# A change to a kernel

A Trainium2 kernel in raw Bass. Each change is traced through the code before it is run; then its result is given, and at the end why.

## The inputs

The reference program's inputs, by name, type and shape:

~~~text
L0_attn_x: float32 [1, 2048, 128]
L0_attn_Wq: float32 [16, 128, 64]
L0_attn_Wk: float32 [16, 128, 64]
L0_attn_Wv: float32 [16, 128, 64]
L0_attn_Wp: float32 [1024, 128]
L0_attn_bp: float32 [128]
L0_attn_rel_table: float32 [33, 16]
L0_ffn_w_gate: float32 [352, 128]
L0_ffn_w_up: float32 [352, 128]
L0_ffn_w_down: float32 [128, 352]
~~~

## The kernel

This version passes the check below. Parts that the changes do not touch are left out, as marked.

~~~python
from contextlib import ExitStack
import concourse.bass as bass
from concourse import mybir
F32 = mybir.dt.float32
F16 = mybir.dt.float16
BF16 = mybir.dt.bfloat16
I32 = mybir.dt.int32
ALU = mybir.AluOpType
ACT = mybir.ActivationFunctionType
AX = mybir.AxisListType
RMAX = bass.bass_isa.ReduceOp.max
P = 128
T = 2048
C = 128
H = 16
D = 64
I = 352
BLOCK = 16
MAX_REL = 16
NT = T // P
NC4 = T // 512
NCH = T // 256
BAND = P + MAX_REL
VW = 2 * D + 2
BIG = 2.0 ** 100
EPS = 1e-5
GROUPS = []
for _c in range(NCH):
    _tiles = [(j, 256) for j in range(2 * _c + 1)] + [(2 * _c + 1, 128)]
    for _a in range(0, len(_tiles), 4):
        GROUPS.append((_c, [(j, 256 * n, w) for n, (j, w) in enumerate(_tiles[_a:_a + 4])]))
NG = len(GROUPS)
LAST_GROUP = [max(g for g in range(NG) if GROUPS[g][0] == c) for c in range(NCH)]
def group_columns(g):
    _, tiles = GROUPS[g]
    return tiles[-1][1] + tiles[-1][2]
def band_regions(g):
    c, tiles = GROUPS[g]
    out = []
    for j, col, _ in tiles:
        if j == 2 * c:
            out.append((col, BAND, 0))
        if j == 2 * c + 1:
            out.append((col, P, 0))
        if j == 2 * c - 1:
            out.append((col, MAX_REL, P))
    return out
BANDED = [g for g in range(NG) if band_regions(g)]
N_BAND = sum(len(band_regions(g)) for g in range(NG))
def bands_through(g):
    return sum(len(band_regions(x)) for x in range(g + 1))
def max_items(tiles):
    items = [([(i, 512 * n, 512, 0)], [4 * i + n]) for i in tiles for n in range((i + 1) // 4)]
    items += [([(i, 512 * ((i + 1) // 4), 384, 0)], [4 * i + (i + 1) // 4]) for i in tiles if i % 4 == 2]
    for keys in (256, 128):
        pair = [i for i in tiles if (i + 1) % 4 == keys // P]
        items.append(([(i, 512 * ((i + 1) // 4), keys, keys * n) for n, i in enumerate(pair)],
                      [4 * i + (i + 1) // 4 for i in pair]))
    return items
NM0 = len(max_items(range(NT // 2)))
MAX_ITEMS = max_items(range(NT // 2)) + max_items(range(NT // 2, NT))
NM = len(MAX_ITEMS)
assert NM % 2 == 0
HI_LAG, LO_LAG, LAG = 2, 3, 4
NR = 5
MAX_AT = 2
PEEL = 6
POOL_LO = {g for g in range(NG) if g in (1, 3, 5, 7, 9, 11, 13, 15, 16, 17, 19)}
DVE_HI = {g for g in range(NG) if g in (2, 4, 8, 12, 14, 16, 18)}
def through(g, kind):
    return sum(1 for x in range(g + 1) if x in kind)
ACT_HI = {g for g in range(NG) if g not in DVE_HI}
DVE_LO = {g for g in range(NG) if g not in POOL_LO}
BANK_USES = {1: ("proj", 1, 3), 3: ("mb", 0, 2), 5: ("mb", 0, 3), 9: ("mb", 1, 0), 11: ("mb", 1, 1),
             14: ("proj", 2, 0), 17: ("proj", 2, 1), 19: ("proj", 2, 2)}
ODD_USES = {7: ("tr", 0, 0), 12: ("tr", 0, 1), 16: ("tr", 0, 2)}
EVEN_USES = {4: ("tr", -1, 3)}
ITEMS_AT = []
_n = 0
for _s in range(MAX_AT, MAX_AT + NG):
    _k = 1 if BANK_USES.get(_s % NG, ("",))[0] == "proj" else 2
    ITEMS_AT.append(list(range(_n, _n + _k)))
    _n += _k
assert _n == NM
PRE_ITEMS = ITEMS_AT[NG - MAX_AT][0]
def slot_items(u, heads):
    h, s = divmod(u, NG)
    head = h if s < MAX_AT else h + 1
    return [(head, n) for n in ITEMS_AT[(s - MAX_AT) % NG]] if head < heads else []
FIRST_USES = [("proj", 0, c) for c in range(NC4)] + [("mb", 0, 0), ("mb", 0, 1)] + [("proj", 1, c) for c in range(3)]
_after = {-1: [("proj", 0, 0)], 1: [("proj", 0, 1)], 3: [("proj", 0, 2)], 5: [("proj", 0, 3)], 11: [("bias", 0, 0)]}
for _n in range(PRE_ITEMS):
    _after.setdefault(12 + _n // 2 if _n < NM0 else 17 + 15 * (_n - NM0) // (PRE_ITEMS - NM0), []).append(("max", 0, _n))
for _v, _use in ((19, ("mb", 0, 0)), (21, ("mb", 0, 1)), (24, ("proj", 1, 0)), (27, ("proj", 1, 1)), (30, ("proj", 1, 2))):
    _after.setdefault(_v, []).append(_use)
PREPARATION = []
for _n in range(-1, 2 * NT):
    PREPARATION += ([("v", 0, _n)] if _n >= 0 else []) + _after.get(_n, [])
assert [e for e in PREPARATION if e[0] in ("proj", "mb")] == FIRST_USES
assert sum(e[0] == "max" for e in PREPARATION) == PRE_ITEMS
def bank_use(u, heads=10 ** 9):
    h, s = divmod(u, NG)
    kind, dh, c = {**BANK_USES, **(ODD_USES if h % 2 else EVEN_USES)}.get(s, (None, 0, 0))
    hh = h + dh
    if kind is None or hh < 0 or hh >= heads:
        return None
    return kind, hh, c
def use_before(u, heads):
    u -= 1
    while u >= 0 and not bank_use(u, heads):
        u -= 1
    return bank_use(u, heads) if u >= 0 else FIRST_USES[-1]
def layer_kernel(nc, x, wq, wk, wv, wp, bp, rel_table, w_gate, w_up, w_down, out):
    band_dram = nc.dram_tensor("band_scratch", (2, H, P * (BAND + 1)), F32, kind="Internal").ap()
    with ExitStack() as ctx:
        def sb(name, shape, dt=F32):
            return ctx.enter_context(nc.sbuf_tensor(name, shape, dt))
        def pb(name, cols):
            return ctx.enter_context(nc.psum_tensor(name, [P, cols], F32))
        def sem(name):
            return ctx.enter_context(nc.semaphore(name))
        st = [pb("scoresT0", 1024), pb("scoresT1", 1024)]
        mx = pb("max_scores", 1024)
        ov = pb("out_acc", 512)
        misc = pb("misc", 512)
        xb = sb("x_tokens", [P, NT, C])
        xt = sb("x_channels", [P, T])
        vo = sb("v_then_out", [P, H, NT * VW // 2])
        v16 = vo[:].rearrange("p h n -> p (h n)").bitcast(F16).rearrange("p (h t w) -> p h t w", h=H, w=VW)
        bias_factor = sb("bias_factor", [P, H, BAND])
        bias_max = sb("bias_max", [P, H, BAND], BF16)
        wqk = [sb(f"wqk{p}", [P, P]) for p in range(2)]
        vs = [sb(f"v_head{p}", [P, NT * VW], F16) for p in range(2)]
        t_hi = sb("qk_hi", [P, T], F16)
        t_lo = sb("qk_lo", [P, T], F16)
        ops = sb("score_operands", [P, 8, T], F16)
        ma = [ops[:, p, :] for p in (0, 1)]
        sa = [ops[:, 2 + p, :] for p in (0, 1)]
        mb = [ops[:, 4 + p, :] for p in (0, 1)]
        sc = [ops[:, 6 + p, :] for p in (0, 1)]
        pr = sb("probs", [P, NR, 1024])
        pp = sb("probs_parts", [P, 8, 1024], F16)
        ph = [pp[:, b, :] for b in range(4)]
        pl = [pp[:, 4 + b, :] for b in range(4)]
        on = sb("out_pair", [P, NT, P])
        mxp = sb("max_parts", [P, NT, 4])
        mxt = sb("max_tiles", [P, NT])
        m16 = sb("max16", [P, NT], F16)
        rden = sb("rden", [P, 2])
        id32 = sb("id32", [P, P])
        id16 = sb("id16", [P, P], F16)
        idb = sb("idb", [P, P], BF16)
        mask_t = sb("mask_keys", [P, P], BF16)
        mask_q = sb("mask_queries", [P, BAND], BF16)
        table = sb("table", [P, H])
        pick = sb("pick", [P, 2 * MAX_REL])
        bands = sb("bands", [P, 2 * MAX_REL])
        zeros = sb("zeros", [P, BAND + 1])
        stat = sb("stat", [P, 5])
        big = sb("largest", [P, 5])
        k8 = sb("scales", [P, 12])
        wraw = sb("w_raw", [P, 6 * C + I])
        wgu = sb("w_gate_up_t", [P, 2 * I])
        wd = sb("w_down_t", [P, 3, C])
        wp_sb = sb("wp", [P, H // 2, C])
        bp_sb = sb("bp", [P, C])
        amax = sb("amax", [P, 4 * I // BLOCK])
        qscale = sb("qscale", [P, 4 * I // BLOCK])
        qinv = sb("qinv", [P, 4 * I // BLOCK])
        bn = sb("bn", [P, 4, 6])
        mv = sb("mv", [P, 4, 2])
        ve = sb("variance_eps", [P, 4])
        rstd = sb("rstd", [P, 4])
        xmax, xscale, xinv = (sb(n, [P, 4 * C // BLOCK]) for n in ("x_amax", "x_qscale", "x_qinv"))
        s_q = k8[:, 0:1]
        e_scale = k8[:, 1:2]
        f_scale = k8[:, 2:3]
        s_v = k8[:, 3:4]
        un_v = k8[:, 4:5]
        pf = pr[:].rearrange("p a b -> p (a b)")
        hf = pp[:].rearrange("p a b -> p (a b)").bitcast(F32)
        of = ops[:].rearrange("p a b -> p (a b)").bitcast(F32)
        qa, qb, res, res2, xa = (pf[:, 0:1408], pf[:, 1408:2816], pf[:, 2816:3328], pf[:, 3328:3840], pf[:, 3840:4352])
        xbb = pf[:, 4352:4864]
        hid, hq, xq, yt = hf[:, 0:1408], hf[:, 1408:2816], hf[:, 2816:3328], hf[:, 3328:3840]
        hqt, xqt = of[:, 0:1536], of[:, 1536:2048]
        bands_in = pf[:, 0:H * BAND]
        wq_all, wk_all, wv_sb = (pf[:, H * BAND:H * BAND + H * D], pf[:, H * BAND + H * D:H * BAND + 2 * H * D], hf[:, 0:H * D])
        v_copy = [hf[:, H * D:H * D + 512], hf[:, H * D + 512:H * D + 1024]]
        v_bank = [st[0][:, 0:512], st[0][:, 512:1024], st[1][:, 0:512], st[1][:, 512:1024], ov[:, 0:512]]
        def ot(pair):
            v = vo[:].rearrange("p (q two) n -> p q (two n)", two=2)
            return v[:, bass.ds(pair, 1), 0:T].rearrange("p q n -> p (q n)")
        x_in, w_in, wv_in, t_in, small_in = sem("x_in"), sem("w_in"), sem("wv_in"), sem("t_in"), sem("small_in")
        consts = sem("consts")
        xt_ready, xt_done = sem("xt_ready"), sem("xt_done")
        stat_ready, big_ready, scales_ready = sem("stat_ready"), sem("big_ready"), sem("scales_ready")
        band_ps, band_row, zero_out, band_out, band_in = sem("band_ps"), sem("band_row"), sem("zero_out"), sem("band_out"), sem("band_in")
        bmax_ready, bfac_ready, xbp_ready = sem("bmax_ready"), sem("bfac_ready"), sem("xbp_ready")
        v_ready, v_hi, v_copied, v_lo, v_lo_pool = (sem(n) for n in ("v_ready", "v_hi", "v_copied", "v_lo", "v_lo_pool"))
        wquant, wt_ready, wt_done = sem("wquant"), sem("wt_ready"), sem("wt_done")
        dve = sem("dve_chain")
        w_loaded = [sem("w_loaded0"), sem("w_loaded1")]
        v_loaded = [sem("v_loaded0"), sem("v_loaded1")]
        proj_ready, qk_hi, qk_lo = sem("proj_ready"), sem("qk_hi_done"), sem("qk_lo_done")
        shuf = [sem(f"shuffled{c}") for c in range(2)]
        mx_filled, mx_reduced, m16_ready = sem("mx_filled"), sem("mx_reduced"), sem("m16_ready")
        mxt_ready = sem("mxt_ready")
        mb_ready, mb_done = sem("mb_ready"), sem("mb_done")
        st_ready, exp_done, hi_act, hi_dve = sem("st_ready"), sem("exp_done"), sem("hi_act"), sem("hi_dve")
        band_done, lo_dve, lo_pool = sem("band_done"), sem("lo_dve"), sem("lo_pool")
        pv_done, rden_ready, norm_done = sem("pv_done"), sem("rden_ready"), sem("norm_done")
        tr_ready, tr_done = sem("tr_ready"), sem("tr_done")
        out_sem = sem("out_sem")
        y_ps, y_sb, yt_ps, res_rd, var_rd, std_rd = (sem(n) for n in ("y_ps", "y_sb", "yt_ps", "res_rd", "var_rd", "std_rd"))
# ... lines 216 to 218 left out
        def at(i, h, per, k):
            return i * (2 * per) + (h * per + k)
        def held(eng, value):
            if not isinstance(value, int):
                eng.compute_val(value)
            return value
        def load_w(sp, i, h):
            p = h % 2
            for n, w in enumerate((wq, wk)):
                src = w[bass.ds(i * 2 + h, 1), :, :].rearrange("o c d -> (o c) d")
                sp.dma_start(wqk[p][:, D * n:D * n + D], src).then_inc(w_loaded[p], 16)
        def shuffle(sp, i, h, half):
            p = h % 2
            parts = held(sp, at(i, h, NC4, 2 * half + 2))
            free = held(sp, at(i, h - 1, NG, 0)) if h >= 2 else 0
            cols = slice(1024 * half, 1024 * half + 1024)
            sp.wait_ge(qk_lo, parts)
# ... lines 236 to 240 left out
            for dst, src in ((ma[p][0:D], t_hi[0:D]), (ma[p][D:P], t_hi[0:D]), (sa[p][D:P], t_lo[D:P]),
                             (mb[p][0:D], t_lo[0:D])):
                sp.dma_start(dst[:, cols], src[:, cols]).then_inc(shuf[half], 16)
        def load_v(sp, i, h):
            p = h % 2
            if h >= 2:
                sp.wait_ge(pv_done, at(i, h - 1, NG, 0))
            src = v16[:, bass.ds(i * 2 + h, 1), :, :].rearrange("p o t w -> p (o t w)")
            sp.dma_start(vs[p][:, :], src).then_inc(v_loaded[p], 16)
        def fetch(sp, i, h, more=True):
            shuffle(sp, i, h, 0)
            if more:
                sp.wait_ge(proj_ready, at(i, h - 1, NC4, NC4))
                load_w(sp, i, h + 1)
            shuffle(sp, i, h, 1)
            load_v(sp, i, h)
        def misc_free(pe, i, event):
            kind, h, c = event
            if kind == "proj":
                pe.wait_ge(qk_lo, at(i, h, NC4, c + 1))
            elif kind == "mb":
                pe.wait_ge(mb_done, at(i, h, NC4, c + 1))
            else:
                pe.wait_ge(tr_done, i * NC4 + ((h - 1) // 2 * NC4 + c + 1))
        def project(pe, i, h, c):
            p = h % 2
            pe.wait_ge(w_loaded[p], i * 32 + (h // 2 + 1) * 32)
            pe.matmul(misc[:, 0:512], wqk[p][:], xt[:, 512 * c:512 * c + 512], start=True, stop=True).then_inc(proj_ready, 1)
        def max_fill(pe, i, h, n):
            p = h % 2
            segs, _ = MAX_ITEMS[n]
            pe.wait_ge(shuf[0 if n < NM0 else 1], i * 160 + 80 * (h + 1))
            if h or n >= 2:
                pe.wait_ge(mx_reduced, at(i, h, NM, n - 1))
            bank = mx[:, 512 * (n % 2):512 * (n % 2) + 512]
            for t, key, keys, col in segs:
                end = (t + 1) * P
                own = key <= t * P < key + keys
                beside = not own and key <= t * P - MAX_REL < key + keys
                last = pe.matmul(bank[:, col:col + keys], ma[p][:, t * P:t * P + P], sa[p][:, key:key + keys],
                                 start=True, stop=not (own or beside))
                if own:
                    a = max(key, t * P - MAX_REL) if t else 0
                    b0 = a - (t * P - MAX_REL)
                    last = pe.matmul(bank[:, col + a - key:col + end - key], idb[:],
                                     bias_max[:, bass.ds(i * 2 + h, 1), b0:BAND].rearrange("p o n -> p (o n)"),
                                     start=False, stop=True)
                if beside:
                    a = t * P - MAX_REL
                    last = pe.matmul(bank[:, col + a - key:col + keys], idb[:],
                                     bias_max[:, bass.ds(i * 2 + h, 1), 0:MAX_REL].rearrange("p o n -> p (o n)"),
                                     start=False, stop=True)
            last.then_inc(mx_filled, 1)
        def spread_max(pe, i, h, c):
            pe.wait_ge(m16_ready, at(i, h, 2, c // 2 + 1))
            for n in range(4):
                t = 4 * c + n
                last = pe.matmul(misc[:, P * n:P * n + P], m16[:, t:t + 1].to_broadcast([P, P]), id16[:],
                                 start=True, stop=True)
            last.then_inc(mb_ready, 1)
        def scores(pe, i, h, g):
            p, b = h % 2, g % 2
            c, tiles = GROUPS[g]
            if h or g >= 2:
                pe.wait_ge(exp_done, at(i, h, NG, g - 1))
            pe.wait_ge(mb_done, at(i, h, NC4, c // 2 + 1))
            for j, col, w in tiles:
                q0 = 256 * c + 256 - w
                diagonal = j >= 2 * c
                o = st[b][:, col:col + w]
                keys = slice(j * P, j * P + P)
                pe.matmul(o, sa[p][:, keys], ma[p][:, q0:q0 + w], start=True, stop=False)
                last = pe.matmul(o, sc[p][:, keys], mb[p][:, q0:q0 + w], start=False, stop=not diagonal)
                if diagonal:
                    last = pe.matmul(st[b][:, col:col + P], idb[:], mask_t[:], start=False, stop=True)
            last.then_inc(st_ready, 1)
        def weigh(pe, i, h, g):
            p, b = h % 2, g % 4
            c, tiles = GROUPS[g]
            first = g == 0 or GROUPS[g - 1][0] != c
            if first:
                pe.wait_ge(v_loaded[p], i * 16 + (h // 2 + 1) * 16)
                if h or c:
                    pe.wait_ge(norm_done, at(i, h, NCH, c))
            kind, done = (POOL_LO, lo_pool) if g in POOL_LO else (DVE_LO, lo_dve)
            pe.wait_ge(done, at(i, h, len(kind), through(g, kind)))
            start = first
            for j, col, w in tiles:
                v_hi1 = vs[p][:, j * VW:j * VW + D + 1]
                v_low = vs[p][:, j * VW + D + 1:j * VW + 2 * D + 1]
                for n in range(w // P):
                    a = n + 2 - w // P
                    o = ov[:, a * (D + 1):a * (D + 1) + D + 1]
                    end = j == 2 * c + a
                    pe.matmul(o, ph[b][:, col + P * n:col + P * n + P], v_hi1, start=start, stop=False,
                              skip_group_check=True)
                    start = False
                    pe.matmul(o, pl[b][:, col + P * n:col + P * n + P], v_hi1, start=False, stop=end,
                              skip_group_check=True)
                    last = pe.matmul(o[:, 0:D], ph[b][:, col + P * n:col + P * n + P], v_low, start=False, stop=end,
                                     skip_group_check=True)
            last.then_inc(pv_done, 1)
        def turn_out(pe, i, h, c):
            pe.wait_ge(norm_done, at(i, h, NCH, 2 * c + 2))
            for n in range(4):
                last = pe.transpose(misc[:, P * n:P * n + P], on[:, 4 * c + n, :], id32[:])
            last.then_inc(tr_ready, 1)
        def qk_high(act, i, h, c):
            act.wait_ge(proj_ready, at(i, h, NC4, c + 1))
            if h:
                act.wait_ge(shuf[c // 2], i * 160 + 80 * h)
            act.activation(t_hi[:, 512 * c:512 * c + 512], misc[:, 0:512], ACT.Copy, scale=s_q).then_inc(qk_hi, 1)
        def keep_max(act, i, h, c):
            act.wait_ge(mb_ready, at(i, h, NC4, c + 1))
            if h:
                act.wait_ge(st_ready, at(i, h - 1, NG, 1))
            act.activation(mb[h % 2][D:P, 512 * c:512 * c + 512], misc[D:P, 0:512], ACT.Copy).then_inc(mb_done, 1)
        def keep_out(act, i, h, c):
            act.wait_ge(tr_ready, i * NC4 + ((h - 1) // 2 * NC4 + c + 1))
            act.activation(ot(i + (h - 1) // 2)[:, 512 * c:512 * c + 512], misc[:, 0:512], ACT.Copy).then_inc(tr_done, 1)
        def exps(act, i, h, g):
            act.wait_ge(st_ready, at(i, h, NG, g + 1))
            if h or g >= NR:
                act.wait_ge(pv_done, at(i, h, NG, g - NR + 1))
            n = group_columns(g)
            act.activation(pr[:, g % NR, 0:n], st[g % 2][:, 0:n], ACT.Exp, scale=e_scale).then_inc(exp_done, 1)
        def prob_high(eng, i, h, g):
            eng.wait_ge(exp_done, at(i, h, NG, g + 1))
            if h or g >= 4:
                eng.wait_ge(pv_done, at(i, h, NG, g - 3))
            if g in BANDED:
                eng.wait_ge(band_done, at(i, h, N_BAND, bands_through(g)))
            n = group_columns(g)
            if g in DVE_HI:
                eng.tensor_copy(ph[g % 4][:, 0:n], pr[:, g % NR, 0:n]).then_inc(hi_dve, 1)
            else:
                eng.activation(ph[g % 4][:, 0:n], pr[:, g % NR, 0:n], ACT.Copy).then_inc(hi_act, 1)
        def band(pool, i, h, g):
            if g not in BANDED:
                return
            probs = held(pool, at(i, h, NG, g + 1))
            for col, w, b0 in band_regions(g):
                o = pr[:, g % NR, col:col + w]
                f = bias_factor[:, bass.ds(i * 2 + h, 1), b0:b0 + w].rearrange("p o n -> p (o n)")
                pool.wait_ge(bfac_ready, 1)
                pool.wait_ge(exp_done, probs)
                pool.tensor_tensor(o, o, f, ALU.mult).then_inc(band_done, 1)
        def prob_low(eng, i, h, g, done):
            kind, hi = (DVE_HI, hi_dve) if g in DVE_HI else (ACT_HI, hi_act)
            eng.wait_ge(hi, at(i, h, len(kind), through(g, kind)))
            n = group_columns(g)
            eng.tensor_tensor(pl[g % 4][:, 0:n], pr[:, g % NR, 0:n], ph[g % 4][:, 0:n], ALU.subtract).then_inc(done, 1)
        def qk_low(v, i, h, c):
            v.wait_ge(qk_hi, at(i, h, NC4, c + 1))
            cols = slice(512 * c, 512 * c + 512)
            v.scalar_tensor_tensor(t_lo[:, cols], misc[:, 0:512], s_q, t_hi[:, cols], ALU.mult, ALU.subtract)\
                .then_inc(qk_lo, 1)
        def max_reduce(v, i, h, n):
            segs, outs = MAX_ITEMS[n]
            v.wait_ge(mx_filled, at(i, h, NM, n + 1))
            keys, a = segs[0][2], 512 * (n % 2)
            flat = mxp[:].rearrange("p t n -> p (t n)")
            if len(segs) == 1:
                dst, src = flat[:, outs[0]:outs[0] + 1], mx[:, a:a + keys]
            else:
                dst = flat[:, outs[0]:outs[1] + 1:outs[1] - outs[0]]
                src = mx[:, a:a + 2 * keys].rearrange("p (s k) -> p s k", k=keys)
            v.tensor_reduce(dst, src, AX.X, ALU.max).then_inc(mx_reduced, 1)
        def max_combine(v, i, h, half):
            rows = slice(NT // 2 * half, NT // 2 * half + NT // 2)
            v.wait_ge(mx_reduced, at(i, h, NM, NM if half else NM0))
            v.tensor_reduce(mxt[:, rows], mxp[:, rows, :], AX.X, ALU.max).then_inc(mxt_ready, 1)
            v.wait_ge(mxt_ready, at(i, h, 2, half + 1))
            if h:
                v.wait_ge(mb_ready, at(i, h - 1, NC4, 2 * half + 2))
            v.tensor_scalar(m16[:, rows], mxt[:, rows], 2.0 ** -21, None, ALU.mult).then_inc(m16_ready, 1)
        def normalise(v, i, h, c):
            v.wait_ge(pv_done, at(i, h, NG, LAST_GROUP[c] + 1))
            o = ov[:, 0:2 * (D + 1)].rearrange("p (a d) -> p a d", a=2)
            if h or c:
                v.wait_ge(norm_done, at(i, h, NCH, c))
            v.reciprocal(rden[:].rearrange("p (a o) -> p a o", o=1), o[:, :, D:D + 1]).then_inc(rden_ready, 1)
            v.wait_ge(rden_ready, at(i, h, NCH, c + 1))
            if h >= 2:
                v.wait_ge(tr_ready, i * NC4 + ((h - 2) // 2 * NC4 + c // 2 + 1))
            v.scalar_tensor_tensor(on[:, 2 * c:2 * c + 2, D * (h % 2):D * (h % 2) + D], o[:, :, 0:D], un_v,
                                   rden[:].rearrange("p (a o) -> p a o", o=1).to_broadcast([P, 2, D]),
                                   ALU.mult, ALU.mult).then_inc(norm_done, 1)
        def lagged(u, lag):
            return divmod(u - lag, NG)
        def slot(engine, eng, i, u, begin=0, end=10 ** 9):
            h, s = divmod(u, NG)
            heads = end // NG
            here = u < end
            old = lambda lag: begin <= u - lag < end
            use = bank_use(u, heads)
            items = slot_items(u, heads)
            if engine == "pe":
                if here:
                    scores(eng, i, h, s)
                if use:
                    misc_free(eng, i, use_before(u, heads))
                    {"proj": project, "mb": spread_max, "tr": turn_out}[use[0]](eng, i, use[1], use[2])
                for head, n in items[:1]:
                    max_fill(eng, i, head, n)
                for head, n in items[1:]:
                    max_fill(eng, i, head, n)
                if old(LAG):
                    weigh(eng, i, *lagged(u, LAG))
            elif engine == "act":
                if here:
                    exps(eng, i, h, s)
                if use:
                    {"proj": qk_high, "mb": keep_max, "tr": keep_out}[use[0]](eng, i, use[1], use[2])
                if old(HI_LAG) and (u - HI_LAG) % NG in ACT_HI:
                    prob_high(eng, i, *lagged(u, HI_LAG))
            elif engine == "pool":
                if old(LO_LAG) and (u - LO_LAG) % NG in POOL_LO:
                    prob_low(eng, i, *lagged(u, LO_LAG), lo_pool)
                if here:
                    band(eng, i, h, s)
            elif engine == "dve":
                if old(HI_LAG) and (u - HI_LAG) % NG in DVE_HI:
                    prob_high(eng, i, *lagged(u, HI_LAG))
                if old(LO_LAG) and (u - LO_LAG) % NG in DVE_LO:
                    prob_low(eng, i, *lagged(u, LO_LAG), lo_dve)
                for head, n in items[:1]:
                    max_reduce(eng, i, head, n)
                for head, n in items[1:]:
                    max_reduce(eng, i, head, n)
                if old(LAG):
                    hh, g = lagged(u, LAG)
                    if g in LAST_GROUP:
                        normalise(eng, i, hh, LAST_GROUP.index(g))
                if use and use[0] == "proj":
                    qk_low(eng, i, use[1], use[2])
                for head, n in items:
                    if n in (NM0 - 1, NM - 1):
                        max_combine(eng, i, head, n // (NM - 1))
        def steps(engine, eng):
            for u in range(PEEL):
                slot(engine, eng, 0, u)
            with eng.Fori(0, H // 2 - 1) as i:
                for u in range(PEEL, PEEL + 2 * NG):
                    slot(engine, eng, i, u)
            for u in range(PEEL, 2 * NG + LAG + 1):
                slot(engine, eng, H // 2 - 1, u, begin=0, end=2 * NG)
        def fp4(v, src, dst, a, b, n, link):
            scales = amax[:, 0:n // BLOCK], qscale[:, 0:n // BLOCK], qinv[:, 0:n // BLOCK]
            fp4_scales(v, src, *scales, n, link)
            link(fp4_divide(v, src, a, scales[2], n))
            fp4_round(v, a, b, n, link)
            return lambda: fp4_multiply(v, a, dst, scales[1], n)
        def blocks(t, n):
            return t[:, 0:n].rearrange("p (b e) -> p b e", e=BLOCK)
        def wide(t, n):
            return t.rearrange("p (b o) -> p b o", o=1).to_broadcast([P, n // BLOCK, BLOCK])
        def fp4_scales(v, src, most, scale, inverse, n, link):
            link(v.tensor_reduce(most, blocks(src, n), AX.X, ALU.max, apply_absolute_value=True))
            link(v.tensor_scalar(scale, most, 1.0 / 6.0, 1e-12, ALU.mult, ALU.max))
            link(v.reciprocal(most, scale))
            link(v.tensor_scalar(inverse, most, 1.0 - 2.0 ** -22, None, ALU.mult))
        def fp4_divide(eng, src, a, inverse, n):
            return eng.tensor_tensor(blocks(a, n), blocks(src, n), wide(inverse, n), ALU.mult)
        def fp4_round(v, a, b, n, link):
            link(v.tensor_scalar(b[:, 0:n].bitcast(I32), a[:, 0:n].bitcast(I32), 0x7F800000, None, ALU.bitwise_and))
            link(v.tensor_scalar(b[:, 0:n], b[:, 0:n], 1.0, 1.5 * 2.0 ** 22, ALU.max, ALU.mult))
            link(v.tensor_tensor(a[:, 0:n], a[:, 0:n], b[:, 0:n], ALU.add))
            link(v.tensor_tensor(a[:, 0:n], a[:, 0:n], b[:, 0:n], ALU.subtract))
        def fp4_multiply(eng, a, dst, scale, n):
            return eng.tensor_tensor(blocks(dst, n), blocks(a, n), wide(scale, n), ALU.mult)
        NH = 2 * I
        def tile_pair(t, k):
            return t[:, NH * k:NH * k + NH]
        def half_scale(t, k):
            return t[:, NH // BLOCK * k:NH // BLOCK * (k + 1)]
        CONSTS_1 = 18
        block = ctx.enter_context(nc.Block())
        @block.sync
        def _(sp):
            sp.dma_start(xb[:], x[0].rearrange("(t p) c -> p t c", p=P)).then_inc(x_in, 16)
            sp.dma_start(wq_all.rearrange("c (h d) -> c h d", h=H), wq.rearrange("h c d -> c h d")).then_inc(w_in, 16)
            sp.dma_start(wk_all.rearrange("c (h d) -> c h d", h=H), wk.rearrange("h c d -> c h d")).then_inc(w_in, 16)
            sp.dma_start(wv_sb.rearrange("c (h d) -> c h d", h=H), wv.rearrange("h c d -> c h d")).then_inc(wv_in, 16)
            load_w(sp, 0, 0)
            load_w(sp, 0, 1)
            sp.wait_ge(consts, 1)
            rows = band_dram.rearrange("s h (p c) -> s h p c", c=BAND + 1)
            tiles = band_dram[:, :, 0:P * BAND].rearrange("s h (p c) -> s h p c", c=BAND)
            sp.dma_start(rows.rearrange("s h p c -> p (s h) c"),
                         zeros[:].rearrange("p (o c) -> p o c", o=1).to_broadcast([P, 2 * H, BAND + 1])).then_inc(zero_out, 16)
            sp.wait_ge(zero_out, 16)
            sp.wait_ge(band_row, 1)
            for s in range(2):
                vals = bands[0:H, MAX_REL * s:MAX_REL * s + MAX_REL].rearrange("h (o e) -> h o e", o=1)
                sp.dma_start(rows[s, :, :, s:s + MAX_REL], vals.to_broadcast([H, P, MAX_REL])).then_inc(band_out, 16)
            sp.wait_ge(band_out, 32)
            sp.dma_start(bias_factor[:], tiles[0].rearrange("h p c -> p h c")).then_inc(band_in, 16)
            sp.dma_start(bands_in.rearrange("p (h c) -> p h c", h=H),
                         tiles[1].rearrange("h p c -> p h c")).then_inc(band_in, 16)
            shuffle(sp, 0, 0, 0)
            shuffle(sp, 0, 0, 1)
            sp.wait_ge(v_lo, NT)
            sp.wait_ge(v_lo_pool, NT)
            load_v(sp, 0, 0)
            fetch(sp, 0, 1)
            with sp.Fori(0, H // 2 - 2) as i:
                fetch(sp, i, 2)
                fetch(sp, i, 3)
            fetch(sp, H // 2 - 2, 2)
            fetch(sp, H // 2 - 2, 3, more=False)
            o = out[0].rearrange("(q t p) c -> q p t c", p=P, t=4)
            for c in range(NC4):
                sp.wait_ge(fin_rd, c + 1)
                sp.dma_start(o[c], res2.rearrange("p (t c) -> p t c", t=4)).then_inc(out_sem, 16)
            sp.wait_ge(out_sem, 16 * NC4)
        @block.gpsimd
        def _(pool):
            pool.memset(zeros[:], 0.0).then_inc(consts, 1)
            pool.memset(id32[:], 0.0).then_inc(consts, 1)
            pool.wait_ge(consts, 2)
            pool.affine_select(out=id32[:], in_=id32[:], compare_op=ALU.not_equal, fill=1.0, base=0,
                               pattern=[[-1, P]], channel_multiplier=1).then_inc(consts, 1)
            pool.memset(pick[:], 0.0).then_inc(consts, 1)
            pool.memset(stat[:], 0.0).then_inc(consts, 1)
            pool.wait_ge(consts, 5)
            pool.affine_select(out=pick[:, 0:MAX_REL], in_=pick[:, 0:MAX_REL], compare_op=ALU.not_equal, fill=1.0,
                               base=-MAX_REL, pattern=[[1, MAX_REL]], channel_multiplier=1).then_inc(consts, 1)
            pool.wait_ge(consts, 6)
            pool.affine_select(out=pick[:, MAX_REL:], in_=pick[:, MAX_REL:], compare_op=ALU.not_equal, fill=1.0,
                               base=-1, pattern=[[-1, MAX_REL]], channel_multiplier=1).then_inc(consts, 1)
            pool.wait_ge(consts, 7)
            pool.affine_select(out=pick[:], in_=pick[:], compare_op=ALU.not_equal, fill=-1.0, base=0,
                               pattern=[[0, 2 * MAX_REL]], channel_multiplier=1).then_inc(consts, 1)
            pool.tensor_copy(idb[:], id32[:]).then_inc(consts, 1)
            pool.tensor_copy(id16[:], id32[:]).then_inc(consts, 1)
            pool.memset(mask_t[:], 0.0).then_inc(consts, 1)
            pool.memset(mask_q[:], 0.0).then_inc(consts, 1)
            pool.wait_ge(consts, 12)
            pool.affine_select(out=mask_t[:], in_=mask_t[:], compare_op=ALU.is_ge, fill=-BIG, base=0,
                               pattern=[[1, P]], channel_multiplier=-1).then_inc(consts, 1)
            pool.affine_select(out=mask_q[:], in_=mask_q[:], compare_op=ALU.is_ge, fill=-BIG, base=MAX_REL,
                               pattern=[[-1, BAND]], channel_multiplier=1).then_inc(consts, 1)
            pool.memset(mxp[:], -BIG).then_inc(consts, 1)
            pool.memset(wraw[:], 0.0).then_inc(consts, 1)
            pool.memset(v16[:, :, :, D:D + 1], 1.0).then_inc(consts, 1)
            pool.memset(v16[:, :, :, VW - 1:VW], 0.0).then_inc(consts, 1)
            pool.wait_ge(stat_ready, 5)
            pool.partition_all_reduce(big[:], stat[:], P, RMAX).then_inc(big_ready, 1)
            pool.wait_ge(big_ready, 1)
            for p in range(2):
                pool.memset(sc[p][D:P, :], -(2.0 ** 15)).then_inc(consts, 1)
            pool.wait_ge(xt_ready, NC4)
            pool.wait_ge(consts, CONSTS_1 + 2)
            pool.wait_ge(small_in, 48)
            pool.tensor_tensor(xb[:], xb[:], bp_sb[:].rearrange("p (o c) -> p o c", o=1).to_broadcast([P, NT, C]),
                               ALU.add).then_inc(xbp_ready, 1)
            for t in range(NT):
                pool.wait_ge(v_copied, t + 1)
                pool.tensor_tensor(v16[:, 8:16, t, D + 1:2 * D + 1], v_copy[t % 2].rearrange("p (h d) -> p h d", d=D),
                                   v16[:, 8:16, t, 0:D], ALU.subtract).then_inc(v_lo_pool, 1)
            pool.wait_ge(bfac_ready, 1)
            steps("pool", pool)
            for c in range(NC4):
                for k in range(2):
                    pool.wait_ge(hscale_rd, 2 * c + k + 1)
                    fp4_divide(pool, tile_pair(hid, k), tile_pair(qa, k), half_scale(qinv, k), NH).then_inc(ha_rd, 1)
                for k in range(2):
                    pool.wait_ge(hr_rd, 2 * c + k + 1)
                    if c:
                        pool.wait_ge(hqt_ps, 2 * c)
                    fp4_multiply(pool, tile_pair(qa, k), tile_pair(hq, k), half_scale(qscale, k), NH).then_inc(hq_rd, 1)
        @block.scalar
        def _(act):
            act.dma_start(table[0:2 * MAX_REL + 1, :], rel_table).then_inc(small_in, 16)
            act.dma_start(bp_sb[:], bp.rearrange("(o c) -> o c", o=1).to_broadcast([P, C])).then_inc(small_in, 16)
# ... lines 617 to 627 left out
            for kind, h, n in PREPARATION:
                if kind == "proj":
                    qk_high(act, 0, h, n)
                elif kind == "mb":
                    keep_max(act, 0, h, n)
                elif kind == "bias":
# ... lines 634 to 647 left out
            def keep_y(c):
                act.wait_ge(y_ps, c + 1)
                if c:
                    act.wait_ge(yt_ps, c)
                act.activation(yt, misc[:, 0:512], ACT.Copy).then_inc(y_sb, 1)
            def root(n):
                act.wait_ge(var_rd, n)
                act.activation(rstd[:], ve[:], ACT.Sqrt).then_inc(std_rd, 1)
            def silu(c, t):
                act.wait_ge(gu_ps, 4 * c + t + 1)
                if c:
                    act.wait_ge(ha_rd, 2 * c - 1 + t // 2)
                act.activation(hid[:, I * t:I * t + I], st[t % 2][:, 0:I], ACT.Silu).then_inc(silu_rd, 1)
            def keep_hid(c, k):
                act.wait_ge(hqt_ps, 2 * c + k + 1)
                if c and k == 0:
                    act.wait_ge(z_ps, c)
                for n in range(2):
                    act.activation(hqt[:, 512 * n + 256 * k:512 * n + 256 * k + 256], mx[:, 256 * n:256 * n + 256], ACT.Copy)
                act.activation(hqt[0:rest, 1024 + 256 * k:1024 + 256 * k + 256], mx[0:rest, 512:768], ACT.Copy)\
                    .then_inc(hqt_rd, 1)
# ... lines 669 to 694 left out
        def _(pe):
# ... lines 696 to 711 left out
            for kind, h, n in PREPARATION:
                if kind == "v":
                    t, half = divmod(n, 2)
                    if n >= 5:
                        pe.wait_ge(*((v_copied, (n - 5) // 2 + 1) if (n - 5) % 2 else (v_lo, (n - 5) // 2 + 1)))
                    pe.matmul(v_bank[n % 5], xt[:, P * t:P * t + P], wv_sb[:, 512 * half:512 * half + 512],
                              start=True, stop=True).then_inc(v_ready, 1)
                elif kind == "bias":
                    pe.wait_ge(bmax_ready, 1)
                elif kind == "max":
                    max_fill(pe, 0, h, n)
                else:
                    if last_use:
                        misc_free(pe, 0, last_use)
                    last_use = (kind, h, n)
                    {"proj": project, "mb": spread_max}[kind](pe, 0, h, n)
            pe.wait_ge(consts, CONSTS_1 + 2)
            pe.wait_ge(v_lo, NT)
# ... lines 730 to 734 left out
            def attend(c):
                if c:
                    pe.wait_ge(res_rd, c)
                for k in range(H // 2):
                    last = pe.matmul(misc[:, 0:512], wp_sb[:, k, :],
                                     vo[:].rearrange("p (a two) n -> p a (two n)", two=2)[:, k, 512 * c:512 * c + 512],
                                     start=(k == 0), stop=(k == H // 2 - 1))
                last.then_inc(y_ps, 1)
            def turn_y(c):
                pe.wait_ge(y_sb, c + 1)
                for n in range(4):
                    last = pe.transpose(misc[:, P * n:P * n + P], yt[:, P * n:P * n + P], id32[:])
                last.then_inc(yt_ps, 1)
            def gate_up(c, t):
                b = st[t % 2]
                if 4 * c + t >= 2:
                    pe.wait_ge(hid_rd, 4 * c + t - 1)
                pe.matmul(b[:, 0:I], xqt[:, P * t:P * t + P], wgu[:, 0:I], start=True, stop=True)
                pe.matmul(b[:, 512:512 + I], xqt[:, P * t:P * t + P], wgu[:, I:2 * I], start=True, stop=True)\
                    .then_inc(gu_ps, 1)
            def turn_hid(c, k):
                pe.wait_ge(hq_rd, 2 * c + k + 1)
                if k or c:
                    pe.wait_ge(hqt_rd, 2 * c + k)
                for n in range(3):
                    rows = min(P, I - P * n)
                    for t in range(2):
                        a = I * (2 * k + t) + P * n
                        last = pe.transpose(mx[0:rows, 256 * n + P * t:256 * n + P * t + P], hq[:, a:a + rows], id32[:])
                last.then_inc(hqt_ps, 1)
            attend(0)
            pe.wait_ge(wquant, 1)
            for n in range(3):
                for t in range(3):
                    w = min(P, I - P * t)
                    if n < 2:
                        last = pe.transpose(st[n][:, P * t:P * t + w], hq[0:w, C * (3 * n + t):C * (3 * n + t) + C],
                                            id32[0:w, 0:w])
                    else:
                        last = pe.transpose(mx[0:w, P * t:P * t + P], hq[:, 6 * C + P * t:6 * C + P * t + w], id32[:])
                last.then_inc(wt_ready, 1)
# ... lines 776 to 805 left out
        def _(v):
            n_links = [0]
            def link(ins):
                n_links[0] += 1
                ins.then_inc(dve, 1)
                v.wait_ge(dve, n_links[0])
            v.wait_ge(consts, 5)
            v.wait_ge(x_in, 16)
            v.tensor_reduce(stat[:, 0:1], xb[:].rearrange("p t c -> p (t c)"), AX.X, ALU.max,
                            apply_absolute_value=True).then_inc(stat_ready, 1)
            v.wait_ge(w_in, 32)
            v.tensor_reduce(stat[:, 1:2], wq_all, AX.X, ALU.max, apply_absolute_value=True).then_inc(stat_ready, 1)
            v.tensor_reduce(stat[:, 2:3], wk_all, AX.X, ALU.max, apply_absolute_value=True).then_inc(stat_ready, 1)
            v.wait_ge(wv_in, 16)
            v.tensor_reduce(stat[:, 4:5], wv_sb, AX.X, ALU.max, apply_absolute_value=True).then_inc(stat_ready, 1)
            v.wait_ge(small_in, 48)
            v.tensor_reduce(stat[0:2 * MAX_REL + 1, 3:4], table[0:2 * MAX_REL + 1, :], AX.X, ALU.max,
                            apply_absolute_value=True).then_inc(stat_ready, 1)
            v.wait_ge(band_ps, 1)
            v.tensor_copy(bands[0:H, :], misc[0:H, 0:2 * MAX_REL]).then_inc(band_row, 1)
            v.wait_ge(big_ready, 1)
            floor, bound, inv = k8[:, 5:6], k8[:, 6:8], k8[:, 8:10]
            link(v.tensor_scalar(floor, big[:, 3:4], 2.0 / C, 1.0 / C, ALU.mult, ALU.max))
            link(v.scalar_tensor_tensor(bound[:, 0:1], big[:, 1:2], big[:, 0:1], floor, ALU.mult, ALU.max))
            link(v.scalar_tensor_tensor(bound[:, 1:2], big[:, 2:3], big[:, 0:1], floor, ALU.mult, ALU.max))
            link(v.reciprocal(inv, bound))
            link(v.tensor_scalar(s_q[0:D], inv[0:D, 0:1], 2.0 ** 15 / C, None, ALU.mult))
# ... lines 833 to 838 left out
            link(v.scalar_tensor_tensor(vb, big[:, 4:5], 1.0, big[:, 0:1], ALU.mult, ALU.mult))
            link(v.tensor_scalar(vb, vb, 1e-30, None, ALU.max))
            link(v.tensor_scalar(un_v, vb, C / 2.0 ** 15, None, ALU.mult))
            link(v.reciprocal(vi, vb))
            v.tensor_scalar(s_v, vi, 2.0 ** 15 / C, None, ALU.mult).then_inc(scales_ready, 1)
            v.wait_ge(scales_ready, 1)
            for kind, h, n in PREPARATION:
                if kind == "proj":
                    qk_low(v, 0, h, n)
                elif kind == "bias":
                    v.wait_ge(band_in, 32)
                    v.wait_ge(consts, 14)
                    v.scalar_tensor_tensor(bias_max[:], bands_in.rearrange("p (h c) -> p h c", h=H), f_scale,
                                           mask_q[:].rearrange("p (o c) -> p o c", o=1).to_broadcast([P, H, BAND]),
                                           ALU.mult, ALU.add).then_inc(bmax_ready, 1)
                elif kind == "max":
                    if n == 0:
                        v.wait_ge(consts, 15)
                    max_reduce(v, 0, h, n)
                    if n == NM0 - 1:
                        max_combine(v, 0, h, 0)
                elif kind == "v" and n % 2 == 0:
                    t, half = divmod(n, 2)
                    if n == 0:
# ... lines 863 to 889 left out
            for c in range(NC4 + 1):
# ... lines 891 to 909 left out
                if c < NC4:
                    for k in range(2):
# ... lines 912 to 915 left out
                        v.wait_ge(hid_rd, 4 * c + 2 * k + 2)
                        if c and k == 0:
                            v.wait_ge(hq_rd, 2 * c)
                        fp4_scales(v, tile_pair(hid, k), half_scale(amax, k), half_scale(qscale, k), half_scale(qinv, k), NH, link)
# ... lines 920 to 927 left out
_INS = ['L0_attn_x', 'L0_attn_Wq', 'L0_attn_Wk', 'L0_attn_Wv', 'L0_attn_Wp', 'L0_attn_bp', 'L0_attn_rel_table',
        'L0_ffn_w_gate', 'L0_ffn_w_up', 'L0_ffn_w_down']
_OUTS = [((1, T, C), 'float32')]
def kernel(**inputs):
# ... lines 932 to 937 left out
    for name in _INS:
        a = _np.ascontiguousarray(inputs[name])
        arrays[f"in_{name}_dram"] = a
        args.append(nc.dram_tensor(f"in_{name}_dram", a.shape, _mybir.dt.from_np(a.dtype), kind="ExternalInput").ap())
    for i, (shape, dtype) in enumerate(_OUTS):
        dt = _mybir.dt.from_np(_np.dtype(dtype))
        args.append(nc.dram_tensor(f"out_{i}_dram", shape, dt, kind="ExternalOutput").ap())
# ... lines 945 to 949 left out
~~~

## The check

Each version is built for the chip and then run in the instruction-level simulator with its race detector on. The run must end, and the outputs must be finite and agree with the reference within bounds. A version can fail by a data race, a semaphore race, a deadlock, NaN or inf, wrong values, a read of memory that it has not written, or a refusal by the build. The simulator fills memory that was never written with NaN and refuses most reads of bytes that still belong to an earlier tile.

## Change 1, to the kernel above

~~~diff
--- before.py
+++ after.py
@@ -64,25 +64,21 @@
 HI_LAG, LO_LAG, LAG = 2, 3, 4
 NR = 5
 MAX_AT = 2
-PEEL = 6
-POOL_LO = {g for g in range(NG) if g in (1, 3, 5, 7, 9, 11, 13, 15, 16, 17, 19)}
-DVE_HI = {g for g in range(NG) if g in (2, 4, 8, 12, 14, 16, 18)}
+PEEL = 7
+POOL_LO = {0, 1, 2, 4, 6, 7, 8, 9, 10, 12, 13, 15, 16, 17, 19}
+DVE_HI = {0, 2, 4, 5, 8, 9, 12, 15, 16, 17, 19}
 def through(g, kind):
     return sum(1 for x in range(g + 1) if x in kind)
 ACT_HI = {g for g in range(NG) if g not in DVE_HI}
 DVE_LO = {g for g in range(NG) if g not in POOL_LO}
-BANK_USES = {1: ("proj", 1, 3), 3: ("mb", 0, 2), 5: ("mb", 0, 3), 9: ("mb", 1, 0), 11: ("mb", 1, 1),
-             14: ("proj", 2, 0), 17: ("proj", 2, 1), 19: ("proj", 2, 2)}
-ODD_USES = {7: ("tr", 0, 0), 12: ("tr", 0, 1), 16: ("tr", 0, 2)}
-EVEN_USES = {4: ("tr", -1, 3)}
-ITEMS_AT = []
-_n = 0
-for _s in range(MAX_AT, MAX_AT + NG):
-    _k = 1 if BANK_USES.get(_s % NG, ("",))[0] == "proj" else 2
-    ITEMS_AT.append(list(range(_n, _n + _k)))
-    _n += _k
-assert _n == NM
-PRE_ITEMS = ITEMS_AT[NG - MAX_AT][0]
+BANK_USES = {1: ("proj", 1, 3), 4: ("mb", 0, 2), 6: ("mb", 0, 3), 10: ("mb", 1, 0), 11: ("mb", 1, 1),
+             14: ("proj", 2, 0), 18: ("proj", 2, 1), 19: ("proj", 2, 2)}
+ODD_USES = {7: ("tr", 0, 0), 13: ("tr", 0, 1), 16: ("tr", 0, 2)}
+EVEN_USES = {5: ("tr", -1, 3)}
+ITEM_COUNTS = [1, 2, 2, 1, 1, 2, 2, 2, 2, 3, 2, 2, 2, 2, 2, 2, 0, 2, 2, 2]
+ITEMS_AT = [list(range(sum(ITEM_COUNTS[:k]), sum(ITEM_COUNTS[:k + 1]))) for k in range(NG)]
+assert sum(ITEM_COUNTS) == NM
+PRE_ITEMS = sum(ITEM_COUNTS[:NG - MAX_AT])
 def slot_items(u, heads):
     h, s = divmod(u, NG)
     head = h if s < MAX_AT else h + 1
@@ -438,15 +434,15 @@
             if engine == "pe":
                 if here:
                     scores(eng, i, h, s)
+                for head, n in items[:1]:
+                    max_fill(eng, i, head, n)
                 if use:
                     misc_free(eng, i, use_before(u, heads))
                     {"proj": project, "mb": spread_max, "tr": turn_out}[use[0]](eng, i, use[1], use[2])
-                for head, n in items[:1]:
-                    max_fill(eng, i, head, n)
+                if old(LAG):
+                    weigh(eng, i, *lagged(u, LAG))
                 for head, n in items[1:]:
                     max_fill(eng, i, head, n)
-                if old(LAG):
-                    weigh(eng, i, *lagged(u, LAG))
             elif engine == "act":
                 if here:
                     exps(eng, i, h, s)
@@ -462,28 +458,27 @@
             elif engine == "dve":
                 if old(HI_LAG) and (u - HI_LAG) % NG in DVE_HI:
                     prob_high(eng, i, *lagged(u, HI_LAG))
+                for head, n in items[:1]:
+                    max_reduce(eng, i, head, n)
+                if old(LAG) and (u - LAG) % NG in LAST_GROUP:
+                    hh, g = lagged(u, LAG)
+                    normalise(eng, i, hh, LAST_GROUP.index(g))
                 if old(LO_LAG) and (u - LO_LAG) % NG in DVE_LO:
                     prob_low(eng, i, *lagged(u, LO_LAG), lo_dve)
-                for head, n in items[:1]:
-                    max_reduce(eng, i, head, n)
                 for head, n in items[1:]:
                     max_reduce(eng, i, head, n)
-                if old(LAG):
-                    hh, g = lagged(u, LAG)
-                    if g in LAST_GROUP:
-                        normalise(eng, i, hh, LAST_GROUP.index(g))
-                if use and use[0] == "proj":
-                    qk_low(eng, i, use[1], use[2])
                 for head, n in items:
                     if n in (NM0 - 1, NM - 1):
                         max_combine(eng, i, head, n // (NM - 1))
+                if use and use[0] == "proj":
+                    qk_low(eng, i, use[1], use[2])
         def steps(engine, eng):
             for u in range(PEEL):
                 slot(engine, eng, 0, u)
             with eng.Fori(0, H // 2 - 1) as i:
                 for u in range(PEEL, PEEL + 2 * NG):
                     slot(engine, eng, i, u)
-            for u in range(PEEL, 2 * NG + LAG + 1):
+            for u in range(PEEL, 2 * NG + max(LAG, *EVEN_USES) + 1):
                 slot(engine, eng, H // 2 - 1, u, begin=0, end=2 * NG)
         def fp4(v, src, dst, a, b, n, link):
             scales = amax[:, 0:n // BLOCK], qscale[:, 0:n // BLOCK], qinv[:, 0:n // BLOCK]
~~~

### Trace

1. Hunks in order.
 - Constants: `PEEL` 6 to 7. New `POOL_LO` (15 groups) and `DVE_HI` (11) move fp16 copies and subtractions between ACT/DVE and POOL/DVE, touching `ph`, `pl`, `hi_act`, `hi_dve`, `lo_dve`, `lo_pool`.
 - `BANK_USES`, `ODD_USES`, `EVEN_USES` move uses of `misc`. `ITEM_COUNTS` redistributes max items and alters `PRE_ITEMS`, touching `mx`, `mxp`, `mx_filled`, `mx_reduced`.
 - PE slot order: first fill, misc use, `weigh`, remaining fills.
 - DVE slot order: high copy, first reduce, `normalise`, `prob_low`, remaining reduces, combine, `qk_low`.
 - The tail's end goes from 45 to 2*20+max(4,5)+1 = 46.

2. Item counts. Groups per chunk are 1,1,2,2,3,3,4,4, so NG = 20 and `LAST_GROUP` = [0,1,3,5,8,11,15,19]. `max_items` gives 6+2+1+1 = 10 = NM0 for the first half and 22+2+1+1 = 26 for the second, so NM = 36. `ITEM_COUNTS` has 20 entries: 18 in the first ten, 18 in the rest, 36 in all. `PRE_ITEMS` = 32 (first 18 entries). Slots hold: s2:0, s3:1-2, s4:3-4, s5:5, s6:6, s7:7-8, s8:9-10, s9:11-12, s10:13-14, s11:15-17, s12:18-19, up to s17:28-29, s18 none, s19:30-31, next s0:32-33, s1:34-35. Preparation does 0..31 for head 0 (last position 17+15*21//22 = 31, inside the range), and u=0 then takes 32,33. No item is skipped or repeated.

3. Can the three-item slot 11 stall or overwrite `mx`? Fill n waits `mx_reduced` for n-1 reductions, meaning item n-2 is done. Fill 17 reuses bank 1 and needs item 15 reduced. On DVE, reduce 15 comes before normalise and reduces 16 and 17, after `prob_high` of group 9, whose inputs come from earlier slots. Fill 15 precedes fill 17 on PE. Fill 18 then needs reduce 16. Banks alternate by n%2 with NM even, so heads join cleanly.

4. Is `max_combine` half 0 still right? Item 9 now shares slot 8 with item 10, so the combine runs after reduce 10. It waits for `mx_reduced` of 10 within the head, and one engine increments that semaphore. It reads `mxp` rows 0-7; item 10 writes tile 8. Its `mb_ready` wait covers the previous head's parts 0 and 1, issued at slots 10 and 11 of the earlier head. Half 1 runs at slot 1 after item 35; its `m16` serves slots 4 and 6. Half 0's serves slots 10 and 11. The next head's item 0 overwrites `mxp` at slot 2, after `v.wait_ge(mxt_ready, ...)` proved the combine complete.

5. `misc` ownership. Even-head uses: 1,4,5,6,10,11,14,18,19. Odd: 1,4,6,7,10,11,13,14,16,18,19. No key collides in the merged dictionary. `use_before` must agree with what was really issued. The peeled u=5 yields head -1 and so no use; the peeled u=6 walks back to u=4. In the loop, u=46 walks back to u=45, `("tr", 1, 3)`. These differ, so slot 6 has to be peeled: PEEL = 7 does that. At u=10 the walk finds u=6 in every iteration. For the tail, heads = 2: u=45 gives tr of head 1, quarter 3, and walks to u=36 (quarter 2), since projections and spreads for heads 2 and 3 are dropped. The range now includes 45, so the last quarter is not lost on PE or ACT.

6. Are any static `if h` guards lost by the new peel? The loop begins at u=7: exps at g=7 (guard 5), high copy at g=5 (guard 4), weigh at g=3 (same chunk as g=2). Head 0's spreads at u=4 and u=6 are peeled; in the loop they are u=44 and 46 with h=2, so `keep_max` has its `st_ready` wait. `normalise` waits on `tr_ready` only for h>=2, so later iterations' head 0 from u=7 on lacks that wait. Does moving quarter 3 to slot 5 expose `on`? Tiles 12-15 are rewritten by chunks 6 and 7, at slots 19 and 23, after `pv_done` of weighs issued on PE after that transpose. The Trainium skill's TensorE page has matmuls starting and completing in program order, and a transpose is a matmul, so `pv_done` implies the transpose ended.

7. `scores` needs `mb_done` c//2+1. Groups 6-11 need 3: `keep_max` at slot 4. Groups 12-19 need 4: slot 6. The next head's groups 0-1 need its first, slot 10; 2-5 its second, slot 11. All precede, and counts rise in that order.

8. Deadlock on PE's new order. `weigh(u-4)` needs `lo(u-4)`, issued in slot u-1 on POOL or DVE; that needs `hi(u-4)`, slot u-2 on ACT or DVE, which needs `pv_done(u-8)` and `band_done(u-4)`. On DVE slot u, `normalise(u-4)` precedes remaining reduces; its weigh precedes remaining fills on PE. The first fill waits at most on DVE slot u-1. No cycle there.
 Adjacent projections: slot 19 waits `qk_lo` from DVE slot 18's end. That slot has `prob_high(16)`, needing `pv_done` through 12 (PE slot 16), and `qk_low`, needing ACT's `qk_high`, behind `exps(18)`, which needs `pv_done` through 13 (PE slot 17). All are earlier than slot 19.
 Transposes: quarter 0 at 27 needs normalise of g=1 (25), quarter 1 at 33 needs g=5 (29), quarter 2 at 36 needs g=11 (35), quarter 3 at 45 needs g=19 (43). In slot 35 weigh and normalise depend on nothing from slot 36.

9. Split sets. All members are under 20; `ACT_HI` and `DVE_LO` = {3,5,11,14,18} are recomputed. Waits use `len(kind)` and `through(g, kind)`, so strides follow the sets. `prob_low` has no `pv_done` wait: is `pl[g % 4]` free? The high copy of the same group waited for `pv_done` g-3 (through g-4) before incrementing `hi`, which either low engine waits on. `pr` is in SBUF, so POOL's reads are legal, in the form already used. The band multiply precedes the high copy through `band_done`, whichever engine copies. POOL's `prob_low(u-3)` before `band(u)` needs only slot u-1 work.

10. Shuffle timing. `proj(2,1)` moves to slot 18; half 0 is then fetched before the fill of item 0 at slot 2. Half 1 follows proj at slot 1, and item 10 is filled at slot 8. `qk_high` waits `shuf[c // 2]` of the previous head before overwriting `t_hi`, and `qk_low` follows `qk_hi`. Lines 236 to 240 of `shuffle` are left out; its printed `free` value is unchanged and item 0 stays at slot 2.

11. After the tail: `normalise` of g=19 at u=43 waits all `pv_done`, so DVE's later reuse of `pr` and `pp` space follows the last weigh as before. Extra step u=45 adds only the transpose and `keep_out`. The waits before `attend` are in left-out lines.

12. Weighing: no fault found. The riskiest new access is the `misc` transpose at slot 5 followed by the spread at slot 6, which differs between the peeled and looped trips; `PEEL = 7` with `misc_free(eng, i, use_before(u, heads))` closes it. What stays uncertain is the left-out code. Forecast: it should pass.

Verdict before the run: it passes the check (chance of passing: 88 in 100).

### Result

The version passed the check.

## Why change 1 passed

A near version deadlocked:

~~~text
DeadlockException: Deadlock detected!
simulate(): machine quiescent with 19 timeline(s) still parked — deadlock:
  core 0 I-1679: parked on SemWait { wait: SyncWait { sync_type: semaphore, id: 156, ant_name: Some("y_ps"), wait_mode: sem_ge_imm, wait_value: Some(1), wait_reg: None }, receive_overhead_ns: 8 }
  core 0 I-227: parked on SemWait { wait: SyncWait { sync_type: semaphore, id: 175, ant_name: Some("fin_rd"), wait_mode: sem_ge_imm, wait_value: Some(1), wait_reg: None }, receive_overhead_ns: 0 }
[cut]
~~~

From that version to this one:

~~~diff
--- before.py
+++ after.py
@@ -479,5 +479,5 @@
                 for u in range(PEEL, PEEL + 2 * NG):
                     slot(engine, eng, i, u)
-            for u in range(PEEL, 2 * NG + LAG + 1):
+            for u in range(PEEL, 2 * NG + max(LAG, *EVEN_USES) + 1):
                 slot(engine, eng, H // 2 - 1, u, begin=0, end=2 * NG)
         def fp4(v, src, dst, a, b, n, link):
~~~

The easiest break is the last output transpose. `EVEN_USES = {5: ("tr", -1, 3)}` puts quarter 3 of a finished pair in slot 5 of the next pair, so the final pair needs step u = 2*20+5 = 45. The near version's `range(PEEL, 2 * NG + LAG + 1)` ends at 44, so no engine runs 45: `turn_out` and `keep_out` for that quarter are never issued. The loop covers seven pairs and the tail the eighth, so `tr_ready` and `tr_done` reach 31 instead of 32. `max(LAG, *EVEN_USES)` gives 5, and the range reaches 45.

The message fits. A wait for `y_ps` ≥ 1 matches `act.wait_ge(y_ps, c + 1)` in `keep_y`, so `attend(0)` never finished; `fin_rd` ≥ 1 matches the sync engine's `sp.wait_ge(fin_rd, c + 1)`. Likely the tensor engine is parked on the full `tr_done` count before `attend(0)`, but that wait is left out and the list is cut. The rule comes from the code: the drain must run to the largest slot that still holds a use of the finished pair, not only to `LAG`. In the kernel before the change that use sat in slot 4, equal to `LAG`, so the old bound sufficed.

On a chip. No chip run of this version is shown, and a pass in the simulator leaves that open.

The trace in hindsight. The forecast was right. Step 5 decided it: u = 45 holds `("tr", 1, 3)` and "the last quarter is not lost on PE or ACT". Step 12 still named `PEEL = 7` as the closing line for the riskiest access; a smaller peel is not run, while the tail bound is the line whose absence a run shows.

Step 3 is false in "reduce 15 comes before normalise": slot 11 has u-4 = 7, which is not in `LAST_GROUP`, so no `normalise` runs there. The conclusion on `mx` stands.

Steps 10 and 11 rest partly on left-out lines, in `shuffle` and before `attend`; the pass settles them for the simulator only.

To carry over. When a software-pipelined kernel moves a trailing use to a later slot of the next trip, recompute the epilogue's last step from that slot as well as from the lag, and check that the final count of its semaphore is still reached.
